# A change to a kernel

A Trainium2 kernel in raw Bass. Each change is traced through the code before it is run; then its result is given, and at the end why.

## The inputs

From the reference program:

~~~python
kernel_name = 'mk_sandwich_d1_jaxref_r4_da72ca'
_drawn_inputs = setup_inputs
def setup_inputs(seed: int=0):
    np.random.seed(seed)
    _w = jnp.asarray
    def _L0_attn_setup():
        import jax, jax.numpy as jnp
        import numpy as np
        DIM = 256
        DIM_HEAD = 64
        HEADS = DIM // DIM_HEAD
        B, N = (2, 512)
        LN_EPS = 1e-05
        RMS_EPS = 1e-08
        def _rmsnorm(x, gamma):
            d = x.shape[-1]
            norm = jnp.linalg.norm(x, axis=-1, keepdims=True) * d ** (-0.5)
            return x / jnp.maximum(norm, RMS_EPS) * gamma
        def _layernorm(x, gamma, beta):
            mu = jnp.mean(x, axis=-1, keepdims=True)
            var = jnp.var(x, axis=-1, keepdims=True)
            return (x - mu) * jax.lax.rsqrt(var + LN_EPS) * gamma + beta
        key = jax.random.key(seed)
        ks = jax.random.split(key, 8)
        s = DIM ** (-0.5)
        return {'x': jax.random.normal(ks[0], (B, N, DIM), dtype=jnp.float32), 'ln_gamma': jnp.ones((DIM,), jnp.float32), 'ln_beta': jnp.zeros((DIM,), jnp.float32), 'q_gamma': jnp.ones((DIM_HEAD,), jnp.float32), 'k_gamma': jnp.ones((DIM_HEAD,), jnp.float32), 'w_q': jax.random.normal(ks[1], (DIM, DIM), jnp.float32) * s, 'w_k': jax.random.normal(ks[2], (DIM, DIM), jnp.float32) * s, 'w_v': jax.random.normal(ks[3], (DIM, DIM), jnp.float32) * s, 'w_o': jax.random.normal(ks[4], (DIM, DIM), jnp.float32) * s, 'b_o': jnp.zeros((DIM,), jnp.float32)}
    _L0_attn_in = _L0_attn_setup()
    def _L0_ffn_setup():
        import jax, jax.numpy as jnp
        import numpy as np
        B, S, H, E = (2, 2048, 256, 8)
        SCALE = 0.5
        key = jax.random.key(seed)
        k1, k2 = jax.random.split(key)
        x = jax.random.normal(k1, (B, S, H), dtype=jnp.float32)
        gate_w = jax.random.normal(k2, (E, H), dtype=jnp.float32) * 0.02
        coeff = SCALE * (1.0 + 0.05 * jnp.arange(E, dtype=jnp.float32))
        expert_w = coeff[:, None, None] * jnp.eye(H, dtype=jnp.float32)
        return {'x': x, 'gate_w': gate_w, 'expert_w': expert_w}
    _L0_ffn_in = _L0_ffn_setup()
    _d = {'L0_attn_x': _L0_attn_in['x'], 'L0_attn_ln_gamma': _L0_attn_in['ln_gamma'], 'L0_attn_ln_beta': _L0_attn_in['ln_beta'], 'L0_attn_q_gamma': _L0_attn_in['q_gamma'], 'L0_attn_k_gamma': _L0_attn_in['k_gamma'], 'L0_attn_w_q': _L0_attn_in['w_q'], 'L0_attn_w_k': _L0_attn_in['w_k'], 'L0_attn_w_v': _L0_attn_in['w_v'], 'L0_attn_w_o': _L0_attn_in['w_o'], 'L0_attn_b_o': _L0_attn_in['b_o'], 'L0_ffn_gate_w': _L0_ffn_in['gate_w'], 'L0_ffn_expert_w': _L0_ffn_in['expert_w']}
    _x0 = _d['L0_attn_x']
    _d['L0_attn_x'] = jax.random.normal(jax.random.fold_in(jax.random.key(seed), 1), (2, 2048, 256), dtype=_x0.dtype)
    del _x0
    return _d
def setup_inputs(seed=0):
    import zlib
    import numpy as np
    out = dict(_drawn_inputs(seed))
    spreads = {'L0_attn_ln_gamma': (1.0, 0.2),
     'L0_attn_ln_beta': (0.0, 0.1),
     'L0_attn_q_gamma': (1.0, 0.2),
     'L0_attn_k_gamma': (1.0, 0.2),
     'L0_attn_b_o': (0.0, 0.1)}
    factors = {}
    for name, (base, spread) in spreads.items():
        noise = np.random.default_rng([zlib.crc32(name.encode()), seed]).standard_normal(out[name].shape)
        drawn = base * np.exp(spread * noise) if base else spread * noise
        out[name] = jnp.asarray(drawn.astype(out[name].dtype))
    for name, factor in factors.items():
        out[name] = (out[name] * factor).astype(out[name].dtype)
    return out
~~~

## The kernel

This version passes the check below. Parts that the changes do not touch are left out, as marked.

~~~python
import math
from contextlib import ExitStack
import concourse.bass as bass
from concourse import mybir
def build(nc, x, wqkvT, woT, weT, wgT, ln_gamma, ln_beta, q_gamma, k_gamma, b_o, out):
    f32, f32r, f16, u32 = mybir.dt.float32, mybir.dt.float32r, mybir.dt.float16, mybir.dt.uint32
    ALU, ACT, AX = mybir.AluOpType, mybir.ActivationFunctionType, mybir.AxisListType
    P = 128
    NB, N, D = x.shape
    DH = q_gamma.shape[0]
    H = D // DH
    KH = D // P
    NE = wgT.shape[1]
    NT = N // P
# ... lines 15 to 17 left out
    NQB = N // QB
    QT = QB // P
    BANK = 512
    STEPS = NQB * NT
# ... lines 22 to 32 left out
    RW = D + 3
    NSL = 2 * -(-(NTOK // P + NE - 1) // 2)
# ... lines 35 to 38 left out
    TIDS = NE + 10
    NRT, NOT, NU = 8, 6, 4
    DG = D + NE
    NP = NT // 2
    with ExitStack() as ctx:
        def sb(name, shape, dt):
            return ctx.enter_context(nc.sbuf_tensor(name, shape, dt))
        def sem(name):
            return ctx.enter_context(nc.semaphore(name))
        x_all = sb("x_all", [P, NT, D], f32)
        wqkv_h, wqkv_l = (sb(n, [P, KH, 3 * D + NE], f32r) for n in ("wqkv_h", "wqkv_l"))
        wo_h, wo_l = (sb(n, [P, KH, DG], f32r) for n in ("wo_h", "wo_l"))
        we_h, we_l = (sb(n, [P, KH, NE * D], f32r) for n in ("we_h", "we_l"))
# ... lines 52 to 54 left out
        attn_x1 = sb("attn_x1", [P, NT * RW], f32)
# ... lines 56 to 64 left out
        whole += [x_all[:, XT + i * TG:XT + (i + 1) * TG, :].rearrange("p t d -> p (t d)") for i in range(NEF - 4)]
# ... lines 66 to 78 left out
        attn = attn_x1[:, 0:NT * D].rearrange("p (t h d) -> p t h d", t=NT, h=H)
        heads_out = attn_x1[:, 0:NT * D].rearrange("p (t d) -> p t d", t=NT)
        x1_all = attn_x1[:, :].rearrange("p (t d) -> p t d", d=RW)
        at = 0
# ... lines 83 to 93 left out
        bq2 = sb("bq2", [2, 3 * D + NE], f32r)
# ... lines 95 to 97 left out
        x_gate = sb("x_gate", [P, NT, NE], f32)
        wosum = sb("wosum", [P, KH], f32)
        wesum, wmean = (sb(n, [P, NE * KH], f32) for n in ("wesum", "wmean"))
# ... lines 101 to 103 left out
        part = sb("part", [P, 4], f32)
# ... lines 105 to 121 left out
        def scratch(at, shape, rows=P):
# ... lines 123 to 126 left out
        gs, prank, pge, prow = (scratch(i * MT * NE, (MT, NE)) for i in range(4))
        pz, pdn, pon, pdd, pup = (scratch(4 * MT * NE + i * NE, (NE,)) for i in range(5))
        prowf = scratch(4 * MT * NE + 5 * NE, (MT,))
        tcmp = scratch(1024, (NSL, NE), 1)
        tnew = scratch(1024 + NSL * NE, (NSL,), 1)
        gm = sb("gm", [P, MT], f32)
        hot = sb("hot", [P, MT, NE], f16)
        rank = sb("rank", [P, NE], f32)
# ... lines 135 to 138 left out
        tid = sb("tid", [P, NB * NT], u32)
        absent = e_x[:, :, :].rearrange("p s n -> p (s n)")[:, 0:2 * RW].bitcast(u32)
        zero8 = sb("zero8", [P, NE], f32)
        chunk_id = sb("chunk_id", [1, NSL], f32)
        cnt, chk, inc, old, full = (sb(n, [P, 2, NE], f32) for n in ("cnt", "chk", "inc", "old", "full"))
# ... lines 144 to 160 left out
        ps_R = bank(6)[:, D:D + MT * NE].rearrange("p (t e) -> p t e", e=NE)
        ps_C = bank(6)[:, D + MT * NE:D + (MT + 1) * NE]
        ps_TX = [bank(i).rearrange("p (k t c) -> p k t c", k=KH, t=2) for i in range(2)]
        ps_U = [bank(2 + i).rearrange("p (t c) -> p t c", t=2) for i in range(NU)]
        ps_T3 = [bank(i).rearrange("p (k t c) -> p k t c", k=KH, t=2) for i in range(2)]
        ps_WT = bank(6).rearrange("p (k n) -> p k n", k=KH)
        ps_BT = bank(7)[:, 0:KH]
        ps_WG = bank(7)[:, 16:16 + KH * NE].rearrange("p (k e) -> p k e", k=KH)
        ps_BG = bank(7)[0:2, 64:64 + NE]
        ps_BQ = bank(6, 2)[0:2, 0:3 * D]
        ps_sum = bank(4)[:, 0:3]
# ... lines 172 to 178 stand in the diff
        raw_wg = sb("raw_wg", [P, KH, NE], f32)
        CQ, CESC, CV, CIV = (c_[:, i:i + 1] for i in range(4))
        tmp = [c_[:, i:i + 1] for i in range(4, 16)]
        def sems(names):
            return [sem("s_" + n) for n in names.split()]
        s_x, s_small, s_wq, s_wo, s_we, s_init, s_sc = (sem("s_" + n) for n in "x small wq wo we init sc".split())
        s_rt = [sem(f"s_rt{i}") for i in range(NRT)]
# ... lines 186 to 192 stand in the diff
        s_rl, s_al, s_k1, s_x1, s_b1, s_k2, s_base, s_gs, s_hot, s_pg, s_tab = sems("rl al k1 x1 b1 k2 base gs hot pg tab")
        s_hl, s_uk, s_fin = sems("hl uk fin")
        s_prepA, s_wh, s_bh, s_wt, s_sd, s_yh, s_sq, s_vh, s_nr, s_hi, s_ke, s_mx = sems("prepA wh bh wt sd yh sq vh nr hi ke mx")
        s_E, s_EhA, s_ah, s_y2, s_r1, s_r2, s_xn, s_weh = sems("E EhA ah y2 r1 r2 xn weh")
        s_hh, s_us, s_ur, s_warm = sems("hh us ur warm")
        s_prepP, s_T, s_P, s_T2, s_mxT, s_mxB = sems("prepP T P T2 mxT mxB")
        s_S, s_PV, s_T3, s_Y, s_R, s_TX, s_U, s_WT, s_WG = sems("S PV T3 Y R TX U WT WG")
        x_d = x.rearrange("b (t p) d -> p (b t) d", p=P)
        out_rows = out.rearrange("b n d -> (b n) d")
        rows_d = nc.dram_tensor("rows_d", (NSL * P, RW), f32).ap()
        def after(eng, signal, count):
            if count > 0:
                eng.wait_ge(signal, count)
# ... lines 206 to 209 left out
            return ap.to_broadcast(shape)
        def swapped(at):
            return at * P // BANK % 2
        def groups(body):
            for gi in range(NG):
                body(gi, first=gi == 0, last=gi == NG - 1)
        ALL = H * STEPS
        END = 4
        def act_casts(s):
            return s % ALL == ALL - 3 or s % 8 == 7 and s % ALL < ALL - END
        def dve_casts(s):
# ... lines 221 to 226 stand in the diff
            return sum(dma_casts(i) for i in range(s + 1) if i % ALL % NHI == s % ALL % NHI)
        block = ctx.enter_context(nc.Block())
        @block.sync
        def _(sp):
            sp.dma_start(x_all[:, 0:TG, :], x_d[:, 0:TG, :]).then_inc(s_x, 16)
            sp.dma_start(raw_wqkv, wqkvT.rearrange("(k p) n -> p k n", p=P)).then_inc(s_wq, 16)
            sp.dma_start(raw_wg[:, :, :], wgT.rearrange("(k p) n -> p k n", p=P)).then_inc(s_small, 16)
            for dst, src in ((qg_row, q_gamma), (kg_row, k_gamma)):
                sp.dma_start(dst[:, :], src.partition_broadcast(P)).then_inc(s_small, 16)
            sp.dma_start(bo_row[:, :], b_o.partition_broadcast(2)).then_inc(s_small, 16)
            sp.dma_start(raw_wo, woT.rearrange("(k p) n -> p k n", p=P)).then_inc(s_wo, 16)
            for gi in range(1, NG):
                after(sp, s_x, gi * 16)
# ... lines 240 to 245 stand in the diff
                    after(sp, s_El, max(s for s in range((b + 1) * ALL) if s % ALL % NEF == 4 + i) + 1)
                    sp.dma_start(x_all[:, at:at + TG, :], x_d[:, b * NT + at:b * NT + at + TG, :]).then_inc(s_xr, 16)
                for gi in range(NG if b + 1 < NB else 0):
                    g = (b + 1) * NG + gi
                    after(sp, s_xn, (g - NG + 1) * TG)
                    after(sp, s_xr, (b + 1) * (NEF - 4) * 16)
                    after(sp, s_x, g * 16)
                    sp.dma_start(x_all[:, gi * TG:(gi + 1) * TG, :], x_d[:, g * TG:(g + 1) * TG, :]).then_inc(s_x, 16)
            after(sp, s_sc, NB * NT * 16)
            for q in range(NPR):
                if q >= NRT:
                    after(sp, s_o[(q - NRT) % NOT], ((q - NRT) // NOT + 1) * 32)
                sp.dma_start(rt[q % NRT], rows_d[q * 2 * P:(q + 1) * 2 * P, :].rearrange("(t p) w -> p t w", p=P)).then_inc(s_rt[q % NRT], 16)
            for i in range(NOT):
                after(sp, s_o[i], len(range(i, NPR, NOT)) * 32)
        @block.gpsimd
        def _(pool):
# ... lines 263 to 278 left out
            pool.iota(second[:, :], [[0, 1]], base=0, channel_multiplier=-1, allow_small_or_imprecise_dtypes=True).then_inc(s_id, 1)
            pool.memset(bq2[:, 3 * D:].bitcast(f32), 0.0).then_inc(s_id, 1)
            after(pool, s_wh, KH + 1)
            pool.tensor_tensor(wqkv_l[:, :, 3 * D:], raw_wg[:, :, :], wqkv_h[:, :, 3 * D:].bitcast(f32), ALU.subtract).then_inc(s_wf, 1)
            for e in range(NE):
                pool.memset(rank[:, e:e + 1], float(NE - e)).then_inc(s_tid, 1)
            pool.iota(tid[:, :], [[P, NB * NT]], base=0, channel_multiplier=1).then_inc(s_tid, 1)
            pool.iota(chunk_id[:, :], [[1, NSL]], base=0, channel_multiplier=0, allow_small_or_imprecise_dtypes=True).then_inc(s_tid, 1)
            pool.memset(absent[:, :], NTOK).then_inc(s_tid, 1)
            pool.memset(zero8[:, :], 0.0).then_inc(s_tid, 1)
            for m in (cnt, chk, inc, old, full):
                pool.memset(m[:, 0, :], 0.0).then_inc(s_tid, 1)
# ... lines 291 to 301 stand in the diff
            def low_expert(w):
                e, k = w // KH, w % KH
# ... lines 304 to 309 stand in the diff
                after(pool, s_T3, b * NP + min(TG // 2 * (gi + 1) + 1, NP))
                pool.tensor_copy(x1_all[:, gi * TG:(gi + 1) * TG, D + 2].bitcast(u32), tid[:, (b * NG + gi) * TG:(b * NG + gi + 1) * TG]).then_inc(s_tid, 1)
            def scatter_tile(b, i):
                p, gb = [(p, gb) for p, (pb, ga, gb) in enumerate(PASSES) if pb == b and ga <= i // TG < gb][0]
                after(pool, s_pg, p * PAGE + PAGE)
                after(pool, s_xn, (b * NG + gb) * TG)
                after(pool, s_tid, TIDS + b * NG + gb)
                after(pool, s_init, 16)
                pool.indirect_dma_start(out=rows_d, out_offset=bass.IndirectOffsetOnAxis(ap=rowat[:, b * NT + i:b * NT + i + 1], axis=0),
                                        in_=x1_all[:, i, :], in_offset=None).then_inc(s_sc, 16)
            after(pool, s_const, 1)
            for b in range(0, NB):
                for gi in range(0, NG):
                    for t in range(TG):
                        n = (b * NG + gi) * TG + t
                        qn = qk_n[t % 2][:, 0:D]
                        qv = qn.rearrange("p (h d) -> p h d", h=H)
                        after(pool, s_qkn, n + 1)
                        pool.tensor_tensor(qv, qv, spread(gq[:, :], 1, H), ALU.mult).then_inc(s_qg, 1)
                        after(pool, s_qg, n + 1)
                        after(pool, s_qs, n)
                        pool.tensor_tensor(q_sq[:, :], qn, qn, ALU.mult).then_inc(s_q2, 1)
# ... lines 332 to 346 stand in the diff
                        after(pool, s_qs, b * NT + NT)
                    if dma_casts(s):
                        after(pool, s_E, s + 1)
                        after(pool, s_PV, s - NHI + 1)
                        if s < NHI:
                            after(pool, s_init, 16)
                        pool.dma_start(high[s % ALL % NHI], whole[s % ALL % NEF]).then_inc(s_cast[s % ALL % NHI], 16)
                after(pool, s_S, (b + 1) * ALL)
                for p, (pb, ga, gb) in enumerate(PASSES):
                    if pb == b:
                        for gi in range(ga, gb):
                            name_tokens(b, gi)
# ... lines 359 to 367 left out
        def _(act):
            for col, src in ((gam, ln_gamma), (bet, ln_beta)):
                for k in range(KH):
                    act.dma_start(col[:, k:k + 1], src[k * P:(k + 1) * P].rearrange("(p o) -> p o", o=1)).then_inc(s_small, 16)
            after(act, s_ones, 1)
            act.activation(warm[:, :], ones[:, 0:1], ACT.Sqrt).then_inc(s_prepA, 1)
            def prepare():
                act.wait_ge(s_wq, 16)
                act.activation(sq[1].rearrange("p (k d) -> p k d", k=KH), raw_wqkv[:, :, 2 * D:3 * D], ACT.Square,
                               accum_out=part[:, 0:1]).then_inc(s_prepA, 1)
                act.wait_ge(s_small, 128)
                act.activation(sq[0][:, 0:KH], gam[:, :], ACT.Square, accum_out=part[:, 1:2]).then_inc(s_prepA, 1)
# ... lines 380 to 386 stand in the diff
            def prepare_bias():
                after(act, s_bq, 1)
                act.activation(bq_hi[:, :], ps_BQ, ACT.Copy).then_inc(s_bh, 1)
                after(act, s_prep, 6)
                act.activation(tmp[7], tmp[6], ACT.Sqrt).then_inc(s_prepA, 1)
            def transposed_output_weights():
                after(act, s_woc, 3)
                act.activation(wo_h[:, :, 0:D], raw_wo, ACT.Copy).then_inc(s_wh, 1)
                after(act, s_WT, 1)
                act.activation(wo_T, ps_WT, ACT.Copy).then_inc(s_wt, 1)
                act.activation(bo_T, ps_BT, ACT.Copy).then_inc(s_wt, 1)
            def gate_of_output():
# ... lines 399 to 403 left out
            for b in range(0, NB):
# ... lines 405 to 409 left out
                    after(act, s_T, g + 1)
                    after(act, s_P, (g - 1) * TG)
                    act.activation(y_both[g % 2][0][:, :, :], ps_T, ACT.Copy).then_inc(s_yh, 1)
                def squares(n, at, t):
                    after(act, s_P, n + 1)
                    after(act, s_ss, n - 1)
                    act.activation(sq[t % 2], ps_QK[t % 2], ACT.Square).then_inc(s_sq, 1)
                    act.activation(v_mm[:, at * H:(at + 1) * H, 0:DH], ps_V[t % 2].rearrange("p (h d) -> p h d", h=H),
                                   ACT.Copy, scale=CV).then_inc(s_vh, 1)
                    act.activation(x_gate[:, at, :], ps_VG[t % 2][:, D:], ACT.Copy,
                                   scale=sd[:, n // TG % 2, t:t + 1]).then_inc(s_vh, 1)
# ... lines 421 to 427 stand in the diff
                    act.activation(nr[:, :], ss[:, :], ACT.Sqrt, scale=1.0 / DH).then_inc(s_nr, 1)
                def high_qk(n, t):
                    qn, qs = qk_n[t % 2], qk_s[t % 2]
                    after(act, s_qg, n + 1)
                    after(act, s_T2, n - 1)
                    for first, at in ((0, 2 * DH), (H, 0)) if swapped(n % NT) else ((0, 0), (H, 2 * DH)):
                        act.activation(qs[:, first:, at:at + DH], qn[:, first * DH:].rearrange("p (h d) -> p h d", d=DH), ACT.Copy).then_inc(s_hi, 1)
                def move_q(n, at):
                    if n == 0:
                        after(act, s_wf, 2)
                    after(act, s_T2, n + 1)
# ... lines 439 to 447 left out
                def a_act(gi, first=False, last=False):
                    g = b * NG + gi
                    for t in range(TG):
                        n, at = g * TG + t, gi * TG + t
                        squares(n, at, t)
                        if not (first and t < 1):
                            high_qk(n - 1, t - 1)
                        norms(n)
                        if t == 0 and not last:
                            root(g + 1)
                        if n == 0:
# ... lines 459 to 466 stand in the diff
                            move_k(n - 2, at - 2)
                            move_q(n - 2, at - 2)
                        if t == 1 and last:
                            root_of_largest()
                after(act, s_Y, b * NP)
                after(act, s_gs, b * NT)
                root(b * NG)
                if b == 0:
                    prepare()
                high_y(b * NG)
                if b == 0:
# ... lines 478 to 481 left out
                def exp_step(hh, h, k):
                    s = hh * STEPS + k
# ... lines 484 to 492 left out
                        after(act, s_PV, j - NHI + 1)
                        after(act, s_E, j + 1)
                        act.activation(high[j % ALL % NHI], whole[j % ALL % NEF], ACT.Copy).then_inc(s_EhA, 1)
                def bias_of(h, qb):
                    return nbias[:, qb, h:h + 1]
                def head_act(b, h):
                    hh = b * H + h
                    for k in range(STEPS):
                        exp_step(hh, h, k)
                        if h == 0 and k == 0:
                            high_qk(end - 1, NT - 1)
# ... lines 504 to 511 stand in the diff
                for h in range(1, H):
                    head_act(b, h)
                def high_attention(i):
                    pr = b * NP + i
                    at = i % 2 * 2 * P
                    after(act, s_T3, pr + 1)
                    after(act, s_Y, pr - 3)
                    act.activation(y_both[i // 2 % 2][0][:, :, at:at + 2 * P].rearrange("p k (t c) -> p k t c", t=2), ps_T3[i % 2], ACT.Copy).then_inc(s_ah, 1)
                def y_squares(i):
                    pr = b * NP + i
                    after(act, s_r1, pr - 1)
                    after(act, s_Y, pr + 1)
                    for t in range(2):
                        act.activation(dump[i % 2 * 2 + t], ps_Y[i][t][:, 0:D], ACT.Square, accum_out=vsum[:, i % 2, t:t + 1]).then_inc(s_y2, 1)
                def y_root(i):
                    pr = b * NP + i
                    after(act, s_y2, 2 * pr + 2)
                    after(act, s_k1, pr - 1)
                    act.activation(sd1[:, i % 2, :], vsum[:, i % 2, :], ACT.Sqrt, bias=eps[:, 0:1], scale=1.0 / D).then_inc(s_r1, 1)
                def x1_root(i):
                    pr = b * NP + i
                    after(act, s_b1, pr * 4 + 4)
                    dev = x1_all[:, 2 * i:2 * i + 2, D + 1]
                    act.activation(dev, dev, ACT.Sqrt, bias=eps[:, 0:1]).then_inc(s_r2, 1)
                def x1_normal(i):
                    pr = b * NP + i
                    after(act, s_k2, 2 * pr + 2)
                    for t in range(2):
                        act.activation(x1_all[:, 2 * i + t, 0:D], x_all[:, 2 * i + t, :], ACT.Identity, bias=shift[:, i % 2, t:t + 1],
# ... lines 541 to 545 left out
                after(act, s_S, (b * H + H) * STEPS)
# ... lines 547 to 579 left out
        def _(dve):
            def prepare():
                dve.wait_ge(s_small, 128)
                after(dve, s_prepP, 1)
                dve.scalar_tensor_tensor(out=raw_wg[:, :, :], in0=spread(ps_gm, 1, KH), scalar=-1.0 / D, in1=raw_wg[:, :, :],
                                         op0=ALU.mult, op1=ALU.add).then_inc(s_wgc, 1)
# ... lines 586 to 593 left out
                dve.tensor_tensor(tmp[5], tmp[4], ps_sum[:, 2:3], ALU.add).then_inc(s_prep, 1)
# ... lines 595 to 600 left out
            def prepare_bias():
                after(dve, s_id, 7)
                after(dve, s_bh, 2)
                dve.scalar_tensor_tensor(out=bq2[:, 0:3 * D], in0=bq_hi[:, :].bitcast(f32), scalar=second[:, 0:1], in1=ps_BQ,
                                         op0=ALU.mult, op1=ALU.add).then_inc(s_b2, 1)
            def constants():
                dve.tensor_tensor(gq[:, :], qg_row[:, :], kg_row[:, :], ALU.mult).then_inc(s_prep, 1)
                after(dve, s_prep, 7)
                dve.tensor_reduce(tmp[0], gq[:, :], AX.X, ALU.max, apply_absolute_value=True).then_inc(s_prep, 1)
# ... lines 610 to 625 left out
            def centre_output_weights():
                dve.wait_ge(s_wo, 16)
                dve.tensor_reduce(wosum[:, :], raw_wo, AX.X, ALU.add).then_inc(s_woc, 1)
# ... lines 629 to 634 left out
                dve.tensor_reduce(bsum[:, :], bo_row[:, :], AX.X, ALU.add).then_inc(s_bc, 1)
# ... lines 636 to 639 left out
            def gate_of_output():
                after(dve, s_wh, KH + 4)
                dve.tensor_tensor(wo_l[:, :, D:], ps_WG, wo_h[:, :, D:].bitcast(f32), ALU.subtract).then_inc(s_wl, 1)
                dve.scalar_tensor_tensor(out=bo2[:, D:], in0=bo_hi[:, D:].bitcast(f32), scalar=second[:, 0:1], in1=ps_BG,
                                         op0=ALU.mult, op1=ALU.add).then_inc(s_wl, 1)
                after(dve, s_wh, KH + 5)
                dve.scalar_tensor_tensor(out=bo2[:, 0:D], in0=bo_hi[:, 0:D].bitcast(f32), scalar=second[:, 0:1], in1=boc[:, :],
                                         op0=ALU.mult, op1=ALU.add).then_inc(s_wl, 1)
            for b in range(0, NB):
                def group_stats(g, gi):
                    dve.wait_ge(s_x, g * 16 + 16)
                    for t in range(TG):
                        dve.bn_stats(st[:, t, :], x_all[:, gi * TG + t, :]).then_inc(s_dve, 1)
# ... lines 653 to 655 left out
                def group_normal(g, gi):
# ... lines 657 to 660 left out
                    for t in range(TG):
                        dve.tensor_scalar(xhat[:, t, :], x_all[:, gi * TG + t, :],
                                          mv[:, t, 0:1], rs[:, t:t + 1], ALU.subtract, ALU.mult).then_inc(s_xh, 1)
# ... lines 664 to 667 left out
                def sums(n, at, t):
                    after(dve, s_sq, n + 1)
                    dve.tensor_reduce(ss[:, :], sq[t % 2].rearrange("p (h d) -> p h d", d=DH), AX.X, ALU.add).then_inc(s_ss, 1)
# ... lines 671 to 685 left out
                                      ps_QK[t % 2].rearrange("p (h d) -> p h d", d=DH),
                                      spread(rn[:, :], 2, DH), ALU.mult).then_inc(s_qkn, 1)
                def low_qk(n, at, t):
                    after(dve, s_hi, 2 * n + 2)
                    qs = qk_s[t % 2]
                    hi = 2 * DH * swapped(at)
                    dve.tensor_tensor(qs[:, :, DH:2 * DH], qk_n[t % 2].rearrange("p (h d) -> p h d", d=DH),
                                      qs[:, :, hi:hi + DH], ALU.subtract).then_inc(s_lo, 1)
                    after(dve, s_q2, n + 1)
                    dve.tensor_reduce(qn2[:, at:at + 1, :].rearrange("p o h -> p (o h)"),
                                      q_sq[:, :].rearrange("p (h d) -> p h d", d=DH), AX.X, ALU.add).then_inc(s_qs, 1)
# ... lines 697 to 703 stand in the diff
                    g = b * NG + gi
                    for t in range(TG):
                        n, at = g * TG + t, gi * TG + t
                        sums(n, at, t)
                        if t == 0 and not last:
                            group_stats(g + 1, gi + 1)
# ... lines 710 to 717 stand in the diff
                            group_normal(g + 1, gi + 1)
                        if t == 2 and not last:
                            low_y(g + 1)
                        if gi == NG - 2 and t == 3:
                            largest(0)
                        if last and t == 0:
                            largest_diagonal(0)
                        if last and t == 2:
                            bias(0)
                def largest(qb):
                    c, half = b * NQB + qb, QT * (qb + 1)
                    after(dve, s_qs, b * NT + half)
                    dve.tensor_reduce(qmx[:, :], qn2[:, half - QT:half, :].rearrange("p t h -> p h t"), AX.X, ALU.max).then_inc(s_mxD, 1)
                def largest_diagonal(qb):
                    c = b * NQB + qb
                    after(dve, s_mxT, c + 1)
                    dve.tensor_reduce(qmT[:, :], ps_mT[qb], AX.X, ALU.max).then_inc(s_mxD, 1)
# ... lines 735 to 740 left out
                def root_of_largest(qb):
                    after(dve, s_root, 9 * b + 1)
                    dve.tensor_scalar(root2[:, :].bitcast(u32), top[:, :].bitcast(u32), 0.5, 532487680.0, ALU.mult, ALU.add).then_inc(s_root, 1)
                    for i in range(2):
# ... lines 745 to 749 left out
                        dve.tensor_tensor(root2[:, :], root2[:, :], quot[:, :], ALU.add).then_inc(s_root, 1)
# ... lines 751 to 753 left out
                def bias(qb):
# ... lines 755 to 762 left out
                    dve.tensor_scalar(nbias[:, qb, :], nbias[:, qb, :], CESC, TOP, ALU.mult, ALU.add).then_inc(s_nb, 1)
# ... lines 764 to 788 left out
                def parts(hh, h, k):
                    s = hh * STEPS + k
# ... lines 791 to 796 left out
                    if act_casts(s):
                        after(dve, s_EhA, casts(act_casts, s))
                    elif dve_casts(s):
                        after(dve, s_E, s + 1)
                        after(dve, s_PV, s - NHI + 1)
                        dve.tensor_copy(high[s % ALL % NHI], whole[s % ALL % NEF]).then_inc(s_EhD, 1)
                        after(dve, s_EhD, casts(dve_casts, s))
                    else:
                        after(dve, s_cast[s % ALL % NHI], 16 * slot_casts(s))
                    dve.tensor_tensor(low[s % ALL % NLO], whole[s % ALL % NEF], high[s % ALL % NHI], ALU.subtract).then_inc(s_El, 1)
                def move_out(h, qb):
                    unit = (b * H + h) * NQB + qb
# ... lines 809 to 816 stand in the diff
                    for i in range(2):
                        at = qb * QT + i * QT // 2
                        dve.tensor_tensor(attn[:, at:at + QT // 2, h, :], ps_O[:, i, :, 0:DH], spread(inverse[:, i, :], 2, DH), ALU.mult).then_inc(s_Oev, 1)
                def head_dve(b, h):
                    hh = b * H + h
                    for k in range(STEPS):
                        if k % NT == OUT and k >= NT:
                            move_out(h, k // NT - 1)
                        if k == OUT and h:
                            move_out(h - 1, NQB - 1)
# ... lines 827 to 834 stand in the diff
                head_dve(b, 0)
                for h in range(1, H):
                    head_dve(b, h)
                def low_attention(i):
                    pr = b * NP + i
                    at = i % 2 * 2 * P
                    hi, lo = y_both[i // 2 % 2]
                    after(dve, s_ah, pr + 1)
                    dve.tensor_tensor(lo[:, :, at:at + 2 * P].rearrange("p k (t c) -> p k t c", t=2), ps_T3[i % 2],
                                      hi[:, :, at:at + 2 * P].rearrange("p k (t c) -> p k t c", t=2).bitcast(f32), ALU.subtract).then_inc(s_al, 1)
                def residual(i):
                    pr = b * NP + i
# ... lines 847 to 852 stand in the diff
                        dve.scalar_tensor_tensor(out=x_all[:, 2 * i + t, :], in0=ps_Y[i][t][:, 0:D],
                                                 scalar=rs1[:, i % 2, t:t + 1], in1=x_all[:, 2 * i + t, :], op0=ALU.mult, op1=ALU.add).then_inc(s_x1, 1)
                def gate_scores(i):
                    at = 2 * i - max(ga for pb, ga, gb in PASSES if pb == b and ga <= i // 2) * TG
                    for t in range(2):
                        dve.scalar_tensor_tensor(out=gs[:, at + t, :], in0=ps_Y[i][t][:, D:], scalar=rs1[:, i % 2, t:t + 1],
                                                 in1=x_gate[:, 2 * i + t, :], op0=ALU.mult, op1=ALU.add).then_inc(s_gs, 1)
                def x1_variance(i):
                    pr = b * NP + i
                    for t in range(2):
                        after(dve, s_x1, 2 * pr + t + 1)
                        dve.bn_stats(st1[:, t, :], x_all[:, 2 * i + t, :]).then_inc(s_b1, 1)
                    after(dve, s_b1, pr * 4 + 2)
                    for t in range(2):
                        dve.bn_aggr(x1_all[:, 2 * i + t, D:D + 2], st1[:, t, :]).then_inc(s_b1, 1)
                def x1_factors(i):
                    pr = b * NP + i
                    after(dve, s_r2, pr + 1)
                    after(dve, s_xn, 2 * (pr - 1))
                    dve.reciprocal(r2[:, i % 2, :], x1_all[:, 2 * i:2 * i + 2, D + 1]).then_inc(s_k2, 1)
                    after(dve, s_k2, 2 * pr + 1)
                    dve.scalar_tensor_tensor(out=shift[:, i % 2, :], in0=x1_all[:, 2 * i:2 * i + 2, D], scalar=-1.0, in1=r2[:, i % 2, :],
                                             op0=ALU.mult, op1=ALU.mult).then_inc(s_k2, 1)
                def choose(p):
# ... lines 877 to 882 left out
                    dve.tensor_reduce(m_, s_, AX.X, ALU.max).then_inc(s_hot, 1)
                    after(dve, s_hot, n + 1)
                    dve.tensor_tensor(h_, s_, spread(m_, 2, NE), ALU.is_equal).then_inc(s_hot, 1)
# ... lines 886 to 888 left out
                    dve.tensor_reduce(m_, h_, AX.X, ALU.max).then_inc(s_hot, 1)
                    after(dve, s_hot, n + 4)
                    dve.tensor_tensor(hot[:, 0:nt, :], rk, spread(m_, 2, NE), ALU.is_equal).then_inc(s_hot, 1)
                def page(p):
# ... lines 893 to 899 left out
                    dve.tensor_tensor(c1, c0, ps_C, ALU.add).then_inc(s_pg, 1)
                    dve.tensor_tensor(r_, ps_R[:, 0:nt, :], spread(c0, 1, nt), ALU.add).then_inc(s_pg, 1)
                    after(dve, s_pg, n + 1)
                    dve.tensor_scalar(pz[:, :], c1, 1.0 / P, (P - 1.0) / (2 * P), ALU.mult, ALU.add).then_inc(s_pg, 1)
# ... lines 904 to 906 left out
                    dve.tensor_scalar(k1, pz[:, :], MAGIC, MAGIC, ALU.add, ALU.subtract).then_inc(s_pg, 1)
# ... lines 908 to 911 left out
                    dve.tensor_tensor_scan(i1, pdn[:, :], zero8[:, :], i0[:, NE - 1:NE], ALU.add, ALU.add).then_inc(s_pg, 1)
# ... lines 913 to 920 left out
                    dve.tensor_tensor(g_, g_, spread(o0, 1, nt), ALU.add).then_inc(s_pg, 1)
                    after(dve, s_pg, n + 12)
                    dve.tensor_tensor(o1, o0, pup[:, :], ALU.add).then_inc(s_pg, 1)
                    after(dve, s_pg, n + 13)
                    dve.scalar_tensor_tensor(out=w_, in0=g_, scalar=float(P), in1=r_, op0=ALU.mult, op1=ALU.add).then_inc(s_pg, 1)
                    after(dve, s_pg, n + 15)
                    dve.tensor_tensor(w_, w_, hot[:, 0:nt, :], ALU.mult).then_inc(s_pg, 1)
                    dve.tensor_tensor(tcmp[:, :, :], spread(chunk_id[:, :], 2, NE), spread(i1[0:1, :], 1, NSL), ALU.is_ge).then_inc(s_pg, 1)
                    after(dve, s_pg, n + 16)
                    dve.tensor_reduce(prowf[:, 0:nt], w_, AX.X, ALU.add).then_inc(s_pg, 1)
                    after(dve, s_pg, n + 17)
                    dve.tensor_reduce(tnew[:, :], tcmp[:, :, :], AX.X, ALU.add).then_inc(s_pg, 1)
# ... lines 933 to 935 left out
                    dve.tensor_tensor(ttab[:, (p + 1) % 2, :], ttab[:, p % 2, :], tnew[:, :], ALU.add).then_inc(s_pg, 1)
# ... lines 937 to 940 left out
                after(dve, s_tid, TIDS)
# ... lines 942 to 964 left out
            dve.tensor_scalar(eoff[:, :], eoff[:, :], (NE - 1) * D, None, ALU.bitwise_and).then_inc(s_tab, 1)
# ... lines 966 to 970 left out
            def base(q):
                after(dve, s_o[q % NOT], q // NOT * 32)
                for t in range(2):
                    dve.tensor_scalar(ot[q % NOT][:, t, :], rt[q % NRT][:, t, 0:D], rt[q % NRT][:, t, D + 1:D + 2], rt[q % NRT][:, t, D:D + 1],
                                      ALU.mult, ALU.add).then_inc(s_base, 1)
            def finish(q):
# ... lines 977 to 980 left out
                for t in range(2):
                    dve.scalar_tensor_tensor(out=ot[q % NOT][:, t, :], in0=ps_U[q % NU][:, t, :], scalar=urs[:, q % 2, t:t + 1],
                                             in1=ot[q % NOT][:, t, :], op0=ALU.mult, op1=ALU.add).then_inc(s_fin, 1)
# ... lines 984 to 992 left out
        def _(pe):
# ... lines 994 to 998 left out
            def prepare():
# ... lines 1000 to 1003 left out
                pe.matmul(ps_sum, ones[:, :], part[:, 0:3], start=True, stop=True).then_inc(s_prepP, 1)
# ... lines 1005 to 1030 left out
            def three(t, w_h, w_l, c0, c1, a_h=y_h, a_l=y_l):
                tok = slice(t * P, (t + 1) * P)
                return [(a[:, k, tok], w[:, k, c0:c1]) for a, w in ((a_h, w_h), (a_l, w_h), (a_h, w_l)) for k in range(KH)]
            def project(n, t):
# ... lines 1035 to 1043 left out
                products(ps_VG[t % 2], three(t % TG, wqkv_h, wqkv_l, 2 * D, 3 * D + NE, *y) + [(ones2[:, :], bq2[:, 2 * D:])]).then_inc(s_P, 1)
# ... lines 1045 to 1058 left out
            for b in range(0, NB):
                def group_T(g):
                    after(pe, s_xh, g * TG + TG)
                    after(pe, s_ys, g)
                    transpose_group(g, s_T)
                def a_pe(gi, first=False, last=False):
                    g = b * NG + gi
                    for t in range(TG):
# ... lines 1067 to 1081 left out
                        if not (first and t < 1) and not (last and t == TG - 1):
# ... lines 1083 to 1091 left out
                after(pe, s_E, b * H * STEPS)
# ... lines 1093 to 1109 left out
                def scores(hh, h, *ks):
                    for part in ("cross", "high"):
                        for s in [hh * STEPS + k for k in ks]:
                            qb, j = s % STEPS // NT, s % NT
                            cross = part == "cross"
                            if cross:
                                after(pe, s_E, s - 2)
                            for c in range(QB // BANK):
                                rows = slice(0, P) if cross else slice(c * DH, (c + 1) * DH)
# ... lines 1119 to 1124 left out
                def pv(hh, h, k):
                    s = hh * STEPS + k
                    j, unit = k % NT, hh * NQB + k // NT
                    after(pe, s_El, s + 1)
                    v = v_mm[:, j * H + h, :]
                    for q in range(QT):
                        first = j == 0 and q % (QT // 2) == 0
                        if first:
                            after(pe, s_Oev, 2 * unit - 1 + q // (QT // 2))
                        o = ps_O[:, q // (QT // 2), q % (QT // 2), :]
                        at = slice(q * P, (q + 1) * P)
                        pe.matmul(o, high[s % ALL % NHI][:, at], v[:, 0:DH + 1], start=first, stop=False, skip_group_check=True)
# ... lines 1137 to 1139 left out
                def head_pe(b, h):
                    hh = b * H + h
                    for k in range(0 if h else LAG, STEPS, 2):
                        scores(hh, h, k, k + 1)
                        for i in (k - LAG, k - LAG + 1):
                            if i >= 2 or i >= 0 and h:
                                pv(hh, h, i)
                            elif h:
                                pv(hh - 1, h - 1, STEPS + i)
                hh = b * H
# ... lines 1150 to 1152 left out
                scores(hh, 0, 0)
                after(pe, s_qkn, end)
                scores(hh, 0, 1)
# ... lines 1156 to 1158 left out
                scores(hh, 0, 2)
                transpose_qk(end - 1, NT - 1)
                scores(hh, 0, 3)
                after(pe, s_qe, end)
                largest_T(1)
                scores(hh, 0, 4, 5)
# ... lines 1165 to 1167 left out
                pv(hh, 0, 0)
                pv(hh, 0, 1)
# ... lines 1170 to 1203 left out
                after(pe, s_E, (b * H + H) * STEPS - 1)
                attention_T(0)
                attention_T(1)
                for k in range(STEPS - LAG, STEPS):
                    pv(b * H + H - 1, H - 1, k)
                after(pe, s_E, (b * H + H) * STEPS)
# ... lines 1210 to 1217 left out
            after(pe, s_weh, NE * KH)
            after(pe, s_wl2, NE * KH)
# ... lines 1220 to 1226 left out
            def expert(q):
                after(pe, s_hl, q + 1)
                after(pe, s_fin, 2 * (q - NU + 1))
                for t in range(2):
                    at = (q % 2 * 2 + t) * P
                    w = pe.value_load(eoff[0:1, 2 * q + t:2 * q + t + 1], min_val=0, max_val=(NE - 1) * D)
                    products(ps_U[q % NU][:, t, :], [(a[:, k, at:at + P], e[:, k, bass.ds(w, D)])
                                                     for a, e in ((y_h, we_h), (y_l, we_h), (y_h, we_l)) for k in range(KH)]).then_inc(s_U, 1)
# ... lines 1235 to 1240 left out
def kernel(**inputs):
# ... lines 1242 to 1247 left out
    arrays = {
# ... lines 1249 to 1251 left out
        "weT": we.transpose(2, 0, 1).reshape(we.shape[2], -1),
# ... lines 1253 to 1266 left out
~~~

## The check

Each version is built for the chip and then run in the instruction-level simulator with its race detector on. The run must end, and the outputs must be finite and agree with the reference within bounds. A version can fail by a data race, a semaphore race, a deadlock, NaN or inf, wrong values, a read of memory that it has not written, or a refusal by the build. The simulator fills memory that was never written with NaN and refuses most reads of bytes that still belong to an earlier tile. The race detector takes semaphore waits and drains, with what follows from them, as order. Queue order serves between TensorE's matmuls and transposes, except in the row-tile case below; on another engine it does not order a compute instruction's write after an earlier compute instruction's read, whatever the distance. It also counts as data races, when nothing orders them, two engines on one PSUM bank and 32-partition quadrant, reads included; two matmuls from different row tiles of one tiling mode into one bank and quadrant; and two Pool instructions in which different Q7 cores both read or both write the same 16 partitions, the cores being counted from each operand's start partition. A wait on an engine's compute instruction covers its earlier compute instructions. Most reads of SBUF or PSUM bytes last written under another tensor's name are refused, padding included.

## Change 1, to the kernel above

~~~diff
--- before.py
+++ after.py
@@ -172,7 +172,8 @@
         ps_mT = [bank(i)[0:H, 2 * P:3 * P] for i in (0, 6)]
         ps_mB = [bank(i)[:, 3 * P:3 * P + H] for i in (0, 6)]
         ps_gm = bank(5)[:, 0:NE]
-        raw_we = attn_x1[:, 0:KH * NE * D].rearrange("p (k n) -> p k n", k=KH)
+        WSLOTS = NT // 2 // KH
+        raw_we = x_all[:, 0:KH * WSLOTS, :].rearrange("p (k e) d -> p k e d", k=KH)
         raw_q = q_T[:, :].bitcast(f32)
         raw_wqkv = raw_q[:, 0:KH * 3 * D].rearrange("p (k n) -> p k n", k=KH)
         raw_wo = raw_q[:, KH * 3 * D:KH * 4 * D].rearrange("p (k n) -> p k n", k=KH)
@@ -186,7 +187,7 @@
         s_o = [sem(f"s_o{i}") for i in range(NOT)]
         s_cast = [sem(f"s_cast{i}") for i in range(NHI)]
         s_id, s_ones, s_wf, s_qg, s_q2 = sems("id ones wf qg q2")
-        s_xr, s_tid, s_wI, s_wr, s_wl2 = sems("xr tid wI wr wl2")
+        s_xr, s_xw, s_tid, s_wI, s_wr, s_wl2 = sems("xr xw tid wI wr wl2")
         s_prep, s_const, s_ws, s_woc, s_wgc, s_bc, s_wm, s_b2, s_bq, s_wl = sems("prep const ws woc wgc bc wm b2 bq wl")
         s_dve, s_dq, s_eps, s_xh, s_ys, s_ss, s_qkn, s_lo, s_vl, s_qe, s_qs, s_mxD, s_nb = sems("dve dq eps xh ys ss qkn lo vl qe qs mxD nb")
         s_EhD, s_El, s_Oev, s_root = sems("EhD El Oev root")
@@ -221,6 +222,11 @@
             return s % ALL >= ALL - END and not act_casts(s)
         def dma_casts(s):
             return not act_casts(s) and not dve_casts(s)
+        def expert_at(s):
+            first, every = 4, 7
+            if s >= first and (s - first) % every == 0 and (s - first) // every < NE * KH:
+                return (s - first) // every
+            return None
         def casts(by, s):
             return sum(by(i) for i in range(s + 1))
         def slot_casts(s):
@@ -240,6 +246,19 @@
                 sp.dma_start(x_all[:, gi * TG:(gi + 1) * TG, :], x_d[:, gi * TG:(gi + 1) * TG, :]).then_inc(s_x, 16)
             after(sp, s_tid, TIDS)
             sp.dma_start(rows_d.rearrange("(s p) w -> p s w", p=P).bitcast(u32), spread(absent[:, :], 1, NSL)).then_inc(s_init, 16)
+            weT_k = weT.rearrange("(k p) (e d) -> p k e d", p=P, d=D)
+            after(sp, s_xh, KH * WSLOTS)
+            for k in range(KH):
+                sp.dma_start(raw_we[:, k], weT_k[:, k, 0:WSLOTS]).then_inc(s_we, 16)
+            for e in range(WSLOTS, NE):
+                after(sp, s_wl2, KH * (e - WSLOTS + 1))
+                after(sp, s_we, 16 * KH)
+                sp.dma_start(raw_we[:, :, e - WSLOTS, :], weT_k[:, :, e]).then_inc(s_we, 16)
+            for e in range(WSLOTS, NE):
+                after(sp, s_wl2, KH * (e + 1))
+                for k in range(KH):
+                    at = k * WSLOTS + e - WSLOTS
+                    sp.dma_start(x_all[:, at, :], x_d[:, at, :]).then_inc(s_xw, 16)
             for b in range(0, NB):
                 for i in range(NEF - 4):
                     at = XT + i * TG
@@ -291,11 +310,11 @@
             pool.memset(ttab[:, 0, :], 0.0).then_inc(s_tid, 1)
             def half_expert(w):
                 e, k = w // KH, w % KH
-                return raw_we[:, k, e * D:(e + 1) * D]
+                return raw_we[:, k, e % WSLOTS, :]
             def add_identity(w):
-                k = w % KH
+                e, k = w // KH, w % KH
+                after(pool, s_we, 16 * (KH + max(e - WSLOTS + 1, 0)))
                 if w == 0:
-                    after(pool, s_we, 16)
                     after(pool, s_id, 4)
                 diagonal = half_expert(w)[:, k * P:(k + 1) * P]
                 pool.tensor_tensor(diagonal, diagonal, ident[:, :], ALU.add).then_inc(s_wI, 1)
@@ -304,6 +323,9 @@
                 half, cols = half_expert(w), slice(e * D, (e + 1) * D)
                 after(pool, s_weh, w + 1)
                 pool.tensor_tensor(half, half, wmean[:, w:w + 1].to_broadcast([P, D]), ALU.add).then_inc(s_wr, 1)
+            def lowest_expert(w):
+                e, k = w // KH, w % KH
+                half, cols = half_expert(w), slice(e * D, (e + 1) * D)
                 after(pool, s_wr, w + 1)
                 pool.tensor_tensor(we_l[:, k, cols], half, we_h[:, k, cols].bitcast(f32), ALU.subtract).then_inc(s_wl2, 1)
             def name_tokens(b, gi):
@@ -332,15 +354,13 @@
                         if n == 0:
                             after(pool, s_wh, KH + 2)
                             pool.tensor_tensor(wo_l[:, :, 0:D], raw_wo, wo_h[:, :, 0:D].bitcast(f32), ALU.subtract).then_inc(s_wf, 1)
-                        if b == 0:
-                            add_identity(n)
-                        if b == 0 and n >= 3:
-                            low_expert(n - 3)
                         if b:
                             scatter_tile(b - 1, n % NT)
                 for s in range(b * ALL, (b + 1) * ALL):
-                    if 8 <= s < 11:
-                        low_expert(NT - 11 + s)
+                    for part, lag in ((add_identity, 0), (low_expert, 4), (lowest_expert, 5)):
+                        w = expert_at(s - lag)
+                        if w is not None:
+                            part(w)
                     if s == b * ALL + 2:
                         after(pool, s_T2, b * NT + NT - 1)
                     if s == b * ALL + 3:
@@ -380,7 +400,6 @@
                 act.activation(sq[0][:, KH:2 * KH], bet[:, :], ACT.Square, accum_out=part[:, 2:3]).then_inc(s_prepA, 1)
                 for k in range(KH):
                     act.activation(wqkv_h[:, k, 0:3 * D], raw_wqkv[:, k, :], ACT.Copy, scale=gam[:, k:k + 1]).then_inc(s_wh, 1)
-                act.dma_start(raw_we, weT.rearrange("(k p) n -> p k n", p=P)).then_inc(s_we, 16)
                 after(act, s_wgc, 1)
                 act.activation(wqkv_h[:, :, 3 * D:], raw_wg[:, :, :], ACT.Copy).then_inc(s_wh, 1)
                 act.activation(ones2[:, :], ones[0:2, :], ACT.Copy).then_inc(s_bh, 1)
@@ -421,7 +440,7 @@
                 def high_expert(w):
                     e, k = w // KH, w % KH
                     after(act, s_wm, 2 * w + 2)
-                    act.activation(we_h[:, k, e * D:(e + 1) * D], raw_we[:, k, e * D:(e + 1) * D], ACT.Identity,
+                    act.activation(we_h[:, k, e * D:(e + 1) * D], raw_we[:, k, e % WSLOTS, :], ACT.Identity,
                                    bias=wmean[:, w:w + 1]).then_inc(s_weh, 1)
                 def norms(n):
                     after(act, s_ss, n + 1)
@@ -459,8 +478,6 @@
                             transposed_output_weights()
                         if n == 1:
                             gate_of_output()
-                        if b == 0 and 2 <= n < NT - 1:
-                            high_expert(n - 2)
                         if t == 2 and not last:
                             high_y(g + 1)
                         if not (first and t < 2):
@@ -504,8 +521,8 @@
                             move_k(end - 2, NT - 2)
                         if h == 0 and k == 1:
                             move_k(end - 1, NT - 1)
-                        if b == 0 and h == 0 and k in (5, 6, 7):
-                            high_expert(NT - 8 + k)
+                        if expert_at(hh * STEPS + k - 2) is not None:
+                            high_expert(expert_at(hh * STEPS + k - 2))
                 after(act, s_warm, 2 * b)
                 act.activation(warm[:, :], ones[:, 0:1], ACT.Exp).then_inc(s_warm, 1)
                 head_act(b, 0)
@@ -697,7 +714,7 @@
                 def expert_mean(w):
                     e, k = w // KH, w % KH
                     after(dve, s_wI, w + 1)
-                    dve.tensor_reduce(wesum[:, w:w + 1], raw_we[:, k, e * D:(e + 1) * D], AX.X, ALU.add).then_inc(s_wm, 1)
+                    dve.tensor_reduce(wesum[:, w:w + 1], raw_we[:, k, e % WSLOTS, :], AX.X, ALU.add).then_inc(s_wm, 1)
                     after(dve, s_wm, 2 * w + 1)
                     dve.tensor_scalar(wmean[:, w:w + 1], wesum[:, w:w + 1], -1.0 / D, None, ALU.mult).then_inc(s_wm, 1)
                 def a_dve(gi, first=False, last=False):
@@ -710,8 +727,6 @@
                         normal_qk(n, t)
                         if n == 1:
                             gate_of_output()
-                        if b == 0 and n >= 1:
-                            expert_mean(n - 1)
                         if not (first and t < 1):
                             low_qk(n - 1, at - 1, t - 1)
                         if t == 0 and not last:
@@ -809,8 +824,6 @@
                     after(dve, s_PV, unit * NT + NT)
                     if unit == b * H * NQB and b:
                         after(dve, s_sc, b * NT * 16)
-                    if unit == 0:
-                        after(dve, s_wl2, NE * KH)
                     inverse = rl[:, unit % 2, :].rearrange("p (b q) -> p b q", b=2)
                     dve.reciprocal(inverse, ps_O[:, :, :, DH]).then_inc(s_rl, 1)
                     after(dve, s_rl, unit + 1)
@@ -827,8 +840,8 @@
                         parts(hh, h, k)
                         if h == 0 and k == 0:
                             largest_out(1)
-                        if b == 0 and h == 0 and k == 2:
-                            expert_mean(NT - 1)
+                        if expert_at(hh * STEPS + k) is not None:
+                            expert_mean(expert_at(hh * STEPS + k))
                         if h == 0 and k == 4:
                             root_of_largest(1)
                             bias(1)
@@ -847,6 +860,8 @@
                     after(dve, s_r1, pr + 1)
                     dve.reciprocal(rs1[:, i % 2, :], sd1[:, i % 2, :]).then_inc(s_k1, 1)
                     after(dve, s_k1, pr + 1)
+                    if pr == 0:
+                        after(dve, s_xw, KH * WSLOTS * 16)
                     if 2 * i == XT:
                         after(dve, s_xr, (b + 1) * (NEF - 4) * 16)
                     for t in range(2):
~~~

### Trace

1. Hunks in order.
 - `raw_we` moves from `attn_x1` to `x_all[:, 0:KH * WSLOTS, :]`, viewed `p k e d`.
 - New semaphore `s_xw`.
 - New `expert_at(s)`.
 - SP gets three new DMA loops: first experts (`s_we`), replacement experts (`s_we`), x tiles put back (`s_xw`).
 - Pool: `half_expert` indexes `e % WSLOTS`, `add_identity` waits on a growing `s_we` count, and `low_expert` is split so that `lowest_expert` increments `s_wl2`.
 - Pool call sites move from projection to the exp steps.
 - ACT loses its weight DMA; `high_expert` is re-indexed and moved.
 - DVE: `expert_mean` is re-indexed and moved; the `s_wl2` wait in `move_out` goes; `residual` gains an `s_xw` wait.

2. Sizes. D = 256, KH = 2, NE = 8, NT = 16, H = 4. `WSLOTS = 16 // 2 // 2 = 4`, so `raw_we` covers x_all tiles 0..7 as k 0..1, e 0..3. The lines giving QB, TG, XT and NEF are left out. Bank pairs for scores fit QB = 1024, hence STEPS = 32 and ALL = 128; TG = 4 and NG = 4 follow from `whole` using TG*D = 1024 columns. XT is not printed; 8 would keep the exp buffers off tiles 0..7. No collision can be claimed from printed lines.

3. Shapes. `raw_we[:, k]` is [128, 4, 256]; `weT_k[:, k, 0:4]` is [128, 4, 256]. `raw_we[:, :, e - WSLOTS, :]` is [128, 2, 256], as is `weT_k[:, :, e]`. The last dim is contiguous and dtypes are f32. These are legal for an SP DMA.

4. Does the first load overwrite x tiles still being read? `after(sp, s_xh, KH * WSLOTS)` waits for 8 normalised tiles, 0..7. Each `tensor_scalar` read of `x_all` carries that increment, and the wait covers the earlier `bn_stats` reads on DVE. The loads of those tiles were awaited by DVE through `s_x`. That closes it.

5. Schedule of the experts. `expert_at` gives w at s = 4 + 7w: w = 0 at 4, w = 8 at 60, w = 15 at 109. On Pool, `add_identity(w)` runs at 4+7w, `low_expert(w)` at 8+7w, `lowest_expert(w)` at 9+7w. The last is at 114, inside block 0. DVE does the mean at 4+7w, ACT the high part at 6+7w. All 16 run once, and no s in block 1 (128 on) satisfies the bound.

6. Deadlock between them? Pool at step s+4 waits for `s_weh`, from ACT after exp step s+2, which waits for `s_wm`, from DVE after `parts(s)`. `parts(s)` may wait for an ACT cast when s % 8 == 7, as at s = 39 (w = 5) and 95 (w = 13). The lag from exp step to j sits in left-out lines 484 to 492; a lag of at most 2 is free of a cycle. No cycle is visible in print.

7. Buffer reuse. The DMA of expert 4 overwrites slot 0 after `after(sp, s_wl2, 2)`: `lowest_expert` of w = 0 and 1 has finished. It waited for `s_wr`, behind `s_weh`, behind `s_wm`, so ACT and DVE reads of that slot are ordered too. Expert 7 waits for 8, i.e. w = 7. The reuse direction is sound.

8. Is the arrival direction sound? The first two DMAs bring `s_we` to 32, and Pool waits for 32 for e = 0..3: a full total. No replacement can add early, because SP waits `s_we` 32 first. Then:
 - e = 4: SP waits `s_wl2` 2 and `s_we` 32, issues; target 48.
 - e = 5: SP waits `s_wl2` 4 and again `after(sp, s_we, 16 * KH)` = 32, issues; target 64.
 - e = 6: `s_wl2` 6, `s_we` 32; target 80.
 - e = 7: `s_wl2` 8, `s_we` 32; target 96.
 The `s_we` count does not grow with e, so nothing makes SP see expert 4's DMA complete before expert 5's is issued.

9. Could the `s_wl2` wait imply it? `s_wl2` = 4 comes from w = 3 at s = 30. Pool's first wait for 48 is in `add_identity(8)` at s = 60. Even `s_wl2` = 8 (w = 7, s = 58) precedes it. So all four replacement DMAs can be issued before any instruction waits on 48, and no chain orders their increments.

10. What does 48 then mean? Sixteen more increments may come from any mix of experts 4, 5, 6 and 7. The Trainium skill's DMA page says completion is not FIFO per issuing engine, and that two DMAs in flight sharing one semaphore can satisfy a count before the earlier one has landed. Pool's `after(pool, s_we, 16 * (KH + max(e - WSLOTS + 1, 0)))` with e = 4 is exactly such an intermediate wait, followed by a read and write of slot 0. The same holds for 64 and 80. In time, expert 4 would land many steps before expert 5 is issued, so values would probably be right, yet order is missing.

11. Other shared DMA counts, for contrast. `s_x` is chained by `after(sp, s_x, gi * 16)`. `s_small` is awaited at its full 128. `s_xw` has eight increments of 16 and is awaited only at 128. None has this form.

12. Putting x back. For e = 4, SP waits `s_wl2` 10 (w = 9), then loads tiles 0 and 4, the slots of expert 4. For e = 7 it waits 16 and loads tiles 3 and 7. `residual` waits `s_xw` 128 before its first use. Later waits on DVE cover the rest, and block 1 reloads come after `s_xn`. Closed.

13. The removed `s_wl2` wait in `move_out` protected `attn` against `raw_we` in `attn_x1`; that alias has gone. PE still waits `s_weh` and `s_wl2` at 16 before the experts.

14. Weighing. The firm finding is step 8: unordered increments on `s_we` meeting an intermediate wait, present on every schedule as a missing order. The data behind it would be racy by the same gap, but the ambiguous count is the more direct report. A hidden ACT lag or XT value is a lesser risk. The forecast is a semaphore race on `s_we` at Pool's wait for 48.

Verdict before the run: it fails with a semaphore race (chance of passing: 14 in 100).

### Result

The version failed with a semaphore race.

~~~text
SemaphoreRace: Pool (I-498) waits for semaphore $104 s_we >= 48, which can be met by SP (I-72) (incremented it to 48) and also by SP (I-81) (incremented it to 96): on hardware the wait may pass after either.
~~~

## Trying a fix

Step 8 found this fault. I-72 is the load of expert 4, reaching 48, and I-81 that of expert 7, reaching 96; both pass the constant SP wait for 32. Each replacement load must wait for its predecessor's full count on `s_we`.

~~~diff
--- before.py
+++ after.py
@@ -253,5 +253,5 @@
             for e in range(WSLOTS, NE):
                 after(sp, s_wl2, KH * (e - WSLOTS + 1))
-                after(sp, s_we, 16 * KH)
+                after(sp, s_we, 16 * (KH + e - WSLOTS))
                 sp.dma_start(raw_we[:, :, e - WSLOTS, :], weT_k[:, :, e]).then_inc(s_we, 16)
             for e in range(WSLOTS, NE):
~~~

SP now waits for 32, 48, 64 and 80 before the loads of experts 4 to 7. Every increment beyond Pool's 48, 64 or 80 is then ordered after those that the wait counted. Each SP wait asks only for loads already issued, so it adds no deadlock. The left-out values of `XT` and the lag in `exp_step` could still hide an overlap or a cycle, a small risk beside the closed count. Chance of passing: 86 in 100.

The patched version passed the check.

The patched version passed, which confirms that chaining SP's waits removes the race; it was not run on a chip. The patch cures the fault: expert 5's load may not be issued until expert 4's has added its 16, and so on. It gives up only the overlap of one replacement load with the next, and no part of the change. The forecast left open `XT` and the lag in `exp_step`; the check reported nothing from either.

## Why change 1 failed

The deciding rule is the detector's: a wait for a count must not be open to increments that are ordered neither after the wait nor after those it counted. The Trainium skill's DMA page gives the hardware reason: a DMA adds up to 16 separate engine increments, and completion is not FIFO per issuing engine. Before the change, one DMA raised `s_we` to 16 and `add_identity(0)` waited for exactly that.

On a chip the same sharing could let Pool read slot 0 before expert 4 has fully landed; the page reports stale partitions from this pattern. How often it would strike here is not run.

The trace in hindsight. The trace's forecast was right. Steps 8 to 10 decided it and hold: step 8 noticed that SP's `s_we` wait stays at 32, step 9 that no chain through `s_wl2` helps, and step 10 named the wait for 48. Recounted: w = 3 ends at s = 30, w = 7 at 58, w = 8 starts at 60, w = 15 ends at 114. Step 2 inferred QB and TG and only supposed XT, since their lines are left out, and step 6 rested on an unseen cast lag. The pass of the patched version, whose one edit leaves those parts alone, settles both doubts for the simulator. Step 10's remark that values "would probably be right" is not run.

To carry over. When a change makes several DMAs add to one semaphore that is awaited at intermediate counts, check that every increment a wait does not count is ordered after that wait or after the increments that it counts. An issuer that waits for each earlier total before the next DMA is one way to get this order; repeating a wait at a constant count says nothing of the DMAs issued after that count was reached.
